# A change to a kernel

A Trainium2 kernel in raw Bass. Each change is traced through the code before it is run; then its result is given, and at the end why.

## The inputs

The reference program's inputs, by name, type and shape:

~~~text
x: float32 [32, 64, 256]
ctx_512: float32 [32, 1601, 64]
L0_xattn_Wq: float32 [256, 256]
L0_xattn_Wkv_expand: float32 [512, 64]
L0_xattn_Wout: float32 [256, 256]
L0_attn_w_gate: float32 [2048, 256]
L0_attn_g_gate: float32 [256]
L0_attn_w_down: float32 [256, 1024]
L0_attn_g_down: float32 [1024]
L0_ffn_gate_w: float32 [16, 256]
L0_ffn_w_gate: float32 [16, 176, 256]
L0_ffn_w_up: float32 [16, 176, 256]
L0_ffn_w_down: float32 [16, 256, 176]
~~~

## The kernel

This version passes the check below. Parts that the changes do not touch are left out, as marked.

~~~python
from contextlib import ExitStack
import numpy as np
import concourse.bass as bass
from concourse import mybir
P = 128
F32 = mybir.dt.float32
F32R = mybir.dt.float32r
BF16 = mybir.dt.bfloat16
ALU = mybir.AluOpType
ACT = mybir.ActivationFunctionType
AX = mybir.AxisListType
B, S, D = 32, 64, 256
SKV, L = 1601, 64
NH = 16
HD = D // NH
INNER = 1024
E, FE, TOPK = 16, 176, 6
T = B * S
NT = T // P
NP = NT // 2
DC = D // P
EPS = 1e-5
ROUND = 1.5 * 2.0 ** 23
MASKED = -1.0e30
HPC = P // HD
HPR = 64 // HD
NCH = E * FE // P
GT = 512
# ... lines 29 to 32 left out
class Bufs:
    def __init__(self, nc, ctx):
        self.nc, self.ctx = nc, ctx
    def sb(self, name, shape, dt=F32):
        return self.ctx.enter_context(self.nc.sbuf_tensor(name, shape, dt))
    def ps(self, name, shape, dt=F32):
        return self.ctx.enter_context(self.nc.psum_tensor(name, shape, dt))
    def sem(self, name):
        return self.ctx.enter_context(self.nc.semaphore(name))
class Hold:
    def __init__(self, eng, sem):
        self.eng, self.sem = eng, sem
    def __call__(self):
        self.eng.nop().then_inc(self.sem, 1)
# ... lines 47 to 56 stand in the diff
    for n in range(first, end):
        nc.vector.bn_aggr(k.row_mv[:, n, :], k.xstats[:, n, :]).then_inc(k.row_mv_ready, 1)
def row_inv_std(nc, k, pool, part):
    first, end = ROW_PARTS[part]
    pool.wait_ge(k.row_mv_ready, end)
    nc.gpsimd.tensor_scalar(k.row_less[:, first:end], k.row_mv[:, first:end, 0], -1.0, 0.0, ALU.mult, ALU.add)
    nc.gpsimd.tensor_scalar(k.row_veps[:, first:end], k.row_mv[:, first:end, 1], EPS, None, ALU.add
                            ).then_inc(k.row_veps_ready, 1)
    pool.wait_ge(k.row_veps_ready, part + 1)
    nc.gpsimd.tensor_tensor(k.row_rstd[:, first:end], k.row_veps[:, first:end], k.minus_half[:, first:end], ALU.pow
                            ).then_inc(k.row_rstd_ready, 1)
# ... lines 68 to 170 stand in the diff
    for n in range(2 * j, 2 * j + 2):
        nc.vector.bn_aggr(k.in_mv[:, n, :], k.xstats[:, n, :]).then_inc(k.in_mv_ready, 1)
def input_rows(nc, k, pool, j):
    cols = slice(2 * j, 2 * j + 2)
# ... lines 175 to 186 left out
    for n in range(2 * j, 2 * j + 2):
        pool.wait_ge(k.centred, n + 1)
        nc.gpsimd.tensor_tensor(k.xg[:, n, :], k.xg[:, n, :], k.g_in[:, :], ALU.mult).then_inc(k.xg_ready, 1)
def input_tops(nc, k, dve, j):
    cols = slice(2 * j, 2 * j + 2)
# ... lines 192 to 194 left out
def input_scales(nc, k, dve, part):
    first, end = INPUT_PARTS[part]
    cols = slice(first, end)
    top, clipped, inverse = (k.top[:, n, cols] for n in range(3))
    step = [6 * part]
    def in_turn(ins):
        ins.then_inc(k.scale_step, 1)
        step[0] += 1
        dve.wait_ge(k.scale_step, step[0])
# ... lines 204 to 207 left out
    in_turn(nc.vector.tensor_scalar(k.dq[:, cols], clipped, k.wmean[:, 0:1], 1.0 / 127.0, ALU.mult, ALU.mult))
    in_turn(nc.vector.reciprocal(inverse, clipped))
    in_turn(nc.vector.tensor_tensor(k.rscale[:, cols], inverse, k.in_norm[:, cols], ALU.mult))
# ... lines 211 to 217 stand in the diff
        h = b.sb("h", [P, 2, D])
        cpair = b.sb("cpair", [P, 2, 2, L])
# ... lines 220 to 227 left out
        prob = b.sb("prob", [P, 4, HPC * S])
        pT = b.sb("pT", [P, 2, 4, P])
        rinv = b.sb("rinv", [P, NH // 2, 2])
# ... lines 231 to 237 stand in the diff
        R2 = b.ps("R2", [P, DC, W2])
# ... lines 239 to 244 stand in the diff
            "q", "qsb", "k", "ksb", "kbd", "v", "vbd"))
        s_score, s_mx, s_sub, s_prob, s_pT, s_pTsb, s_at, s_rinv, s_norm = (b.sem("a_" + n) for n in (
            "score", "mx", "sub", "prob", "pT", "pTsb", "at", "rinv", "norm"))
# ... lines 248 to 257 stand in the diff
                sp.dma_start(k.g_in[:, :], g_gate.unsqueeze(0).to_broadcast([P, D])).then_inc(k.bit_loaded, 16)
                sp.dma_start(k.g_hid[:, :], g_down.unsqueeze(0).to_broadcast([P, INNER])).then_inc(k.bit_loaded, 16)
            @block.vector
            def _(dve):
                def low_h(i):
                    need(dve, s_hThi, i + 1)
                    need(dve, s_q, i)
                    nc.vector.tensor_tensor(hT_lo[:, :, :], R0[:, :, :], hT_hi[:, :, :].bitcast(F32),
                                            ALU.subtract).then_inc(s_hTlo, 1)
                def low_c(i):
                    need(dve, s_cThi, i + 1)
                    rows = cst[L:2 * L, i % 2, :, :, :]
                    cT = R1[L:2 * L, 0, :].rearrange("p (b s) -> p b s", b=4).unsqueeze(2).to_broadcast([L, 4, 2, S])
                    nc.vector.tensor_tensor(rows, cT, rows.bitcast(F32), ALU.subtract).then_inc(s_cTlo, 1)
                def shifted(j, u):
# ... lines 273 to 279 left out
                    nc.vector.tensor_tensor(sub[:, r, :, :], sc, mx[:, r, :].unsqueeze(2).to_broadcast([P, HPC, S]),
                                            ALU.subtract).then_inc(s_sub, 1)
                def normed(j, t):
                    need(dve, s_at, 4 * j + 2 * t + 2)
                    need(dve, s_norm, 2 * j + t)
                    nc.vector.reciprocal(rinv[:, :, :], psO[:, :, 2 * HD:2 * HD + 2]).then_inc(s_rinv, 1)
                    need(dve, s_rinv, 2 * j + t + 1)
                    need(dve, s_oT, j)
                    nc.vector.tensor_tensor(
                        o[:, t, :].rearrange("p (g a d) -> p g a d", g=NH // 2, a=2),
                        psO[:, :, 0:2 * HD].rearrange("p g (a d) -> p g a d", a=2),
                        rinv[:, :, :].unsqueeze(3).to_broadcast([P, NH // 2, 2, HD]), ALU.mult).then_inc(s_norm, 1)
                def out_low(j):
                    need(dve, s_oThi, j + 1)
                    nc.vector.tensor_tensor(oT_lo[:, :, :], R2[:, :, :], oT_hi[:, :, :].bitcast(F32),
                                            ALU.subtract).then_inc(s_oTlo, 1)
                def residual(j):
                    need(dve, s_out, j + 1)
                    nc.vector.tensor_tensor(k.x[:, 2 * j:2 * j + 2, :], R2[:, :, :], k.x[:, 2 * j:2 * j + 2, :],
                                            ALU.add).then_inc(s_x1, 1)
# ... lines 300 to 309 stand in the diff
                for i in range(NP + 3):
                    one, two, three, four = i < NP, 0 < i <= NP, 1 < i <= NP + 1, i > 2
                    if four:
                        residual(i - 3)
                    if one:
# ... lines 315 to 321 stand in the diff
                    if 0 <= i - 3 < EARLY_PAIRS:
# ... lines 323 to 327 left out
                    if 0 <= i - 4 < EARLY_PAIRS:
# ... lines 329 to 334 stand in the diff
                        out_low(i - 2)
# ... lines 336 to 348 stand in the diff
                    need(pool, s_hT, i)
                    for t in range(2):
                        n = 2 * i + t
                        nc.gpsimd.tensor_scalar(h[:, t, :], k.x[:, n, :], k.row_less[:, n:n + 1],
                                                k.row_rstd[:, n:n + 1], ALU.add, ALU.mult).then_inc(s_h, 1)
                def keys(i):
                    need(pool, s_ksb, i + 1)
                    need(pool, s_score, 2 * (i - 1))
                    for hh in range(HPR):
                        nc.gpsimd.tensor_scalar(kbd[:, i % 2, :, hh, :], k_sb[:, :, :], k.headmask[:, hh:hh + 1], 1.0,
                                                ALU.mult, ALU.mult).then_inc(s_kbd, 1)
                def ternary(j, n):
                    part = (slice(None), slice(4 * j, 4 * j + 4), slice(None)) if n == 0 else \
# ... lines 362 to 366 left out
                    nc.gpsimd.tensor_scalar(w, w, wrec[:, n:n + 1], ROUND, ALU.mult, ALU.add).then_inc(s_tern, 1)
                    pool.wait_ge(s_tern, first + 1)
# ... lines 369 to 378 stand in the diff
                        if i == 0:
                            row_inv_std(nc, k, pool, 1)
# ... lines 381 to 391 stand in the diff
                        input_rows(nc, k, pool, i - 3)
                    if i in TERNARY_TURNS:
                        for n in range(2):
# ... lines 395 to 401 stand in the diff
                    nc.scalar.activation(hT_hi[:, :, :], R0[:, :, :], ACT.Copy).then_inc(s_hThi, 1)
# ... lines 403 to 405 left out
                    nc.scalar.activation(cst[:, i % 2, :, :, :], cT, ACT.Copy).then_inc(s_cThi, 1)
                def queries(i):
                    need(act, s_q, i + 1)
                    need(act, s_score, 2 * (i - 1))
                    nc.scalar.activation(q_sb[:, i % 2, :, :], R2[:, :, :], ACT.Copy).then_inc(s_qsb, 1)
                def keys(i):
                    need(act, s_k, i + 1)
                    need(act, s_kbd, HPR * i)
                    nc.scalar.activation(k_sb[:, :, :], R0[:, :, :], ACT.Copy).then_inc(s_ksb, 1)
                def exps(j, u):
# ... lines 416 to 418 left out
                    nc.scalar.activation(prob[:, u, :].rearrange("p (h s) -> p h s", h=HPC), sub[:, u % 2, :, :],
                                         ACT.Exp, scale=float(HD) ** -0.5).then_inc(s_prob, 1)
                def probs_out(j, u):
# ... lines 422 to 424 left out
                    nc.scalar.activation(pT[:, u % 2, :, :], psT[u % 2][:, :, :], ACT.Copy).then_inc(s_pTsb, 1)
# ... lines 426 to 431 stand in the diff
                            k.vbd[rows, j % 2, 2 * half:2 * half + 2, :, head * HD:(head + 1) * HD],
                            R1[rows, :, :].rearrange("p b (g a d) -> p b g a d", g=NH // 2, a=2)[:, :, :, head, :],
                            ACT.Copy)
                    last.then_inc(s_vbd, 1)
                def out_high(j):
# ... lines 437 to 456 stand in the diff
                        probs_out(i - 2, 2)
                        probs_out(i - 2, 3)
                    if two:
                        exps(i - 1, 1)
# ... lines 461 to 466 stand in the diff
                        out_high(i - 2)
                    if two:
# ... lines 469 to 476 stand in the diff
                    for c, (lh, ll, rh, rl) in enumerate(parts):
                        nc.tensor.matmul(out, ll, rh, start=(c == 0), stop=False)
# ... lines 479 to 484 stand in the diff
                        need(pe, s_h, 2 * i + t + 1)
                        for c in range(DC):
                            last = nc.tensor.transpose(R0[:, c, t * P:(t + 1) * P], h[:, t, c * P:(c + 1) * P],
                                                       k.ident[:, :])
                    last.then_inc(s_hT, 1)
                    need(pe, s_vbd, 2 * (i - 1))
                    need(pe, s_ctxpair, i + 1)
                    for t in range(2):
                        last = nc.tensor.transpose(R1[:, 0, t * P:(t + 1) * P],
                                                   cpair[:, t, :, :].rearrange("p a l -> p (a l)"), k.ident[:, :])
                    last.then_inc(s_cT, 1)
# ... lines 496 to 501 stand in the diff
                                                             hT_hi[:, c, :], hT_lo[:, c, :]) for c in range(DC)])
# ... lines 503 to 508 stand in the diff
                        out = R0[:, m, :].rearrange("p (b s) -> p b s", b=4)
                        nc.tensor.matmul(out, k.wkvT_lo[:, cols], c, start=True, stop=False)
                        last = nc.tensor.matmul(out, k.wkvT_hi[:, cols], c, start=False, stop=True)
# ... lines 512 to 522 left out
                def scores(j, t):
                    if t == 0:
# ... lines 525 to 530 stand in the diff
                                         skip_group_check=True)
                    for m in range(DC):
                        for bb in range(2):
                            for r in range(2):
                                tok = slice(t * P + bb * S, t * P + (bb + 1) * S)
                                rows = slice(r * 64, (r + 1) * 64)
                                out = psS[r][bb * S:(bb + 1) * S, m * HPR * S:(m + 1) * HPR * S]
                                last = nc.tensor.matmul(out.rearrange("p (h s) -> p h s", h=HPR),
                                                        q_sb[rows, j % 2, m, tok], kbd[rows, j % 2, m, :, tok],
                                                        start=False, stop=True, skip_group_check=True)
# ... lines 541 to 546 stand in the diff
                        last = nc.tensor.transpose(psT[u % 2][:, hp, :], prob[:, u, hp * P:(hp + 1) * P],
                                                   k.ident[:, :])
# ... lines 549 to 574 left out
                def project(j):
                    need(pe, s_oTlo, j + 1)
                    for t in range(2):
                        tok = slice(t * P, (t + 1) * P)
# ... lines 579 to 584 stand in the diff
                        probs_transposed(i - 2, 0)
# ... lines 586 to 592 stand in the diff
                    if three:
                        attend(i - 2, 0)
                        attend(i - 2, 1)
                        probs_transposed(i - 2, 2)
                        probs_transposed(i - 2, 3)
                    if one:
                        queries(i)
# ... lines 600 to 607 stand in the diff
                    if three:
# ... lines 609 to 619 stand in the diff
        xr = b.sb("xr", [P, 2, D])
# ... lines 621 to 634 left out
        psQ = b.ps("psQ", [P, DC, P])
        psH = b.ps("psH", [P, IC, P])
        psD = b.ps("psD", [P, D])
        (s_round, s_wT, s_wTsb, s_wTact, s_xr, s_qT, s_qTsb, s_gate, s_v, s_silu, s_hid, s_ssq, s_hg) = (
            b.sem("b_" + n) for n in ("round", "wT", "wTsb", "wTact", "xr", "qT", "qTsb", "gate", "v", "silu", "hid",
                                      "ssq", "hg"))
# ... lines 641 to 647 left out
        with nc.Block() as block:
            @block.sync
            def _(sp):
                sp.dma_start(k.gw[:, :], k.gate_w).then_inc(k.gw_loaded, 16)
                for u in range(W_RING):
                    load_unit(sp, k, u)
            @block.vector
            def _(dve):
# ... lines 656 to 741 left out
            def _(pool):
                for j in (6, 7):
                    input_rows(nc, k, pool, j)
                def gained(n):
                    need(pool, s_hid, n + 1)
                    need(pool, s_hr, n - 1)
                    nc.gpsimd.tensor_tensor(hg[:, n % 2, :], hid[:, n % 2, :], k.g_hid[:, :], ALU.mult
                                            ).then_inc(s_hg, 1)
                def inv_rms(n):
                    par = n % 2
                    need(pool, s_ssq, n + 1)
                    need(pool, s_hscale, n - 1)
                    nc.gpsimd.tensor_scalar(rms[:, par, 0:1], ssq[:, par:par + 1], 1.0 / INNER, EPS, ALU.mult,
                                            ALU.add).then_inc(s_meansq, 1)
                    need(pool, s_meansq, n + 1)
                    nc.gpsimd.tensor_tensor(rms[:, par, 1:2], rms[:, par, 0:1], k.minus_half[:, 0:1],
                                            ALU.pow).then_inc(s_rms, 1)
                def hidden_dequant(n):
                    need(pool, s_clip, n + 1)
                    need(pool, s_x2, n - 3)
                    nc.gpsimd.tensor_scalar(dqh[:, n % 4:n % 4 + 1], hsmall[:, n % 2, 1:2], k.wmean[:, 1:2],
                                            1.0 / 127.0, ALU.mult, ALU.mult).then_inc(s_dqh, 1)
                for n in range(NT + 1):
                    if n < NT:
                        gained(n)
                        inv_rms(n)
                    if n > 0:
                        hidden_dequant(n - 1)
            @block.scalar
            def _(act):
# ... lines 772 to 778 left out
                def squares(n):
# ... lines 780 to 782 left out
                    nc.scalar.activation(hsq[:, :], hid[:, n % 2, :], ACT.Square,
                                         accum_out=ssq[:, n % 2:n % 2 + 1]).then_inc(s_ssq, 1)
# ... lines 785 to 811 left out
            def _(pe):
# ... lines 813 to 875 left out
W_RING = 4
W_UNITS = [(m, j) for j in range(NCH // 2) for m in range(3)]
def unit_sources(k, u):
    m, j = W_UNITS[u]
    first, end = 2 * P * j, 2 * P * (j + 1)
    if m < 2:
        rows = k.expert_w[m].rearrange("e f d -> (e f) d")[first:end, :]
# ... lines 883 to 892 left out
    for cols, src in unit_sources(k, u):
# ... lines 894 to 896 left out
def moe_stage(nc, k):
    with ExitStack() as ctx:
        b = Bufs(nc, ctx)
        tiles = GT // P
# ... lines 901 to 908 left out
        gwT_hi, gwT_lo = (b.sb(f"gwT_{p}", [P, DC, E], F32R) for p in ("hi", "lo"))
# ... lines 910 to 923 left out
        psT = b.ps("psT", [P, 2, D])
# ... lines 925 to 932 left out
        (s_lgT, s_lgTsb, s_lg, s_lgsb, s_ex, s_step, s_share, s_cwT, s_wT, s_whi, s_wlo) = (
            b.sem("r_" + n) for n in (
                "lgTd", "lgTsb", "lg", "lgsb", "exd", "step", "shared", "cwTd", "wT", "whi", "wlo"))
# ... lines 936 to 943 left out
        landed, count = [], [0] * W_RING
# ... lines 945 to 947 left out
        def targets(u):
            m, j = W_UNITS[u]
            if m < 2:
                cols = slice(2 * P * j, 2 * P * (j + 1))
# ... lines 952 to 964 left out
        with nc.Block() as block:
            @block.sync
            def _(sp):
# ... lines 968 to 1010 left out
            def _(pool):
                x2_v, out_v = k.x2_dram, k.out_v
                def row(i):
                    n = 2 * i
                    if i == 2:
                        pool.wait_ge(k.x2_spilled, 16)
                    nc.gpsimd.tensor_scalar(h_rows(i, 0), k.x[:, n, :], k.mv[:, n, 0:1], rstd[:, n:n + 1],
                                            ALU.subtract, ALU.mult).then_inc(s_h0, 1)
                for part, cols in enumerate((slice(0, 2), slice(2, NT))):
                    nc.gpsimd.tensor_scalar(veps[:, cols], k.mv[:, cols, 1], EPS, None, ALU.add).then_inc(s_pool, 1)
                    pool.wait_ge(s_pool, part + 1)
                    nc.gpsimd.tensor_tensor(rstd[:, cols], veps[:, cols], k.minus_half[:, cols], ALU.pow
                                            ).then_inc(s_rstd, 1)
                    pool.wait_ge(s_rstd, part + 1)
                    if part == 0:
                        row(0)
                for i in range(1, NP):
                    row(i)
                pool.wait_ge(s_hT, 6)
                pool.dma_start(res[:, :, :], x2_v[:, 0:tiles, :]).then_inc(s_res, 16)
                with pool.Fori(0, NG - 1) as g:
                    pool.wait_ge(s_out, seen(2 * g + 2))
                    pool.dma_start(out_v[:, bass.ds(tiles * g, tiles), :], res[:, :, :]).then_inc(k.stored, 16)
                    pool.wait_ge(k.stored, 16 * g + 16)
                    pool.dma_start(res[:, :, :], x2_v[:, bass.ds(tiles * g + tiles, tiles), :]).then_inc(s_res, 16)
            @block.tensor
            def _(pe):
# ... lines 1038 to 1055 left out
                def shares(u):
# ... lines 1057 to 1059 left out
                    ps = psW[(u + 1) % 2][0:E, :, :].rearrange("p t d -> p (t d)")
# ... lines 1061 to 1063 left out
                def rows(i):
# ... lines 1065 to 1073 left out
                def logits(i):
# ... lines 1075 to 1078 left out
                    cols = slice(i * 2 * P, (i + 1) * 2 * P)
# ... lines 1080 to 1094 left out
                def front(g, s):
                    n = g * NCH + s
                    rows = slice(s * P, (s + 1) * P)
# ... lines 1098 to 1109 left out
                def back(n, s, g):
# ... lines 1111 to 1113 left out
                    for m in range(DC):
                        cols = slice(m * P, (m + 1) * P)
# ... lines 1116 to 1174 left out
            def _(act):
# ... lines 1176 to 1248 left out
            def _(dve):
                credit(dve, s_t, s_a, s_alo, s_out)
                def low_weights(u):
                    hi, lo = targets(u)
# ... lines 1253 to 1261 left out
                step = [0]
                def in_turn(ins):
                    ins.then_inc(s_step, 1)
                    step[0] += 1
# ... lines 1266 to 1308 left out
                def output(g, half):
                    dve.wait_ge(s_T, 2 * g + half + 1)
                    dve.wait_ge(s_res, 16 * g + 16)
                    rows = res[:, 2 * half:2 * half + 2, :]
# ... lines 1313 to 1319 left out
                for i in range(NP + 1):
# ... lines 1321 to 1324 left out
                    if i < NP:
                        cols = slice(i * 2 * P, (i + 1) * 2 * P)
# ... lines 1327 to 1373 left out
def build(nc, x, ctx_in, Wq, Wkv, Wout, w_gate, g_gate, w_down, g_down, gate_w, e_gate, e_up, e_down, out):
    k = Kept()
    with ExitStack() as ctx:
        b = Bufs(nc, ctx)
        k.ident = b.sb("ident", [P, P])
        k.x = b.sb("x_tok", [P, NT, D])
        k.w_stage = [b.sb(f"w_stage{n}", [P, 2, 2 * P]) for n in range(W_RING)]
        k.w_loaded = [b.sem(f"w_loaded{n}") for n in range(W_RING)]
        k.gw = b.sb("gw", [E, D])
        k.gw_loaded = b.sem("gw_loaded")
# ... lines 1384 to 1391 stand in the diff
        k.last_stored = b.sem("last_stored")
        with ExitStack() as xctx:
            xb = Bufs(nc, xctx)
            k.identb = xb.sb("identb", [P, P], BF16)
            k.xstats = xb.sb("x_stats", [P, NT, 6])
            k.ones = xb.sb("ones", [P, P])
            k.wg_nat = xb.sb("wg_nat", [P, 2 * INNER // P, D])
            k.wd_nat = xb.sb("wd_nat", [P, DC, INNER])
# ... lines 1400 to 1402 left out
            k.wgq = xb.sb("wgq", [P, 2 * INNER // P, D], BF16)
            k.wdq = xb.sb("wdq", [P, DC, INNER], BF16)
            k.wmean = xb.sb("wmean", [P, 2])
# ... lines 1406 to 1413 left out
            (k.in_stats, k.in_mv_ready, k.in_less_ready, k.in_tmp_ready, k.centred, k.in_norm_ready, k.xg_ready,
             k.top_ready, k.scale_step) = (xb.sem("in_" + n) for n in (
                 "stats", "mvd", "lessd", "tmpd", "centred", "normd", "xgd", "topd", "scale_step"))
            with ExitStack() as actx:
                a = Bufs(nc, actx)
                k.ctx = a.sb("ctx_tok", [P, NT, L])
                k.causal = a.sb("causal", [P, HPC, S], BF16)
                k.headmask = a.sb("headmask", [P, HPR])
# ... lines 1422 to 1425 left out
                k.row_stats_ready, k.row_mv_ready, k.row_veps_ready, k.row_rstd_ready = (
                    a.sem("row_" + n) for n in ("statd", "mvd", "vepsd", "rstdd"))
                k.vbd = a.sb("vbd", [P, 2, 4, NH // 2, 2 * HD + 2])
# ... lines 1429 to 1436 stand in the diff
                k.wdT = a.sb("wdT", [P, IC, D], BF16)
# ... lines 1438 to 1440 left out
        k.h_hi, k.h_lo = (b.sb(f"h3T_{p}", [P, DC, T], F32R) for p in ("hi", "lo"))
# ... lines 1442 to 1444 left out
        k.cw_stored = [b.sem(f"cw_stored{g}") for g in range(NG)]
# ... lines 1446 to 1464 left out
~~~

## The check

Each version is built for the chip and then run in the instruction-level simulator with its race detector on. The run must end, and the outputs must be finite and agree with the reference within bounds. A version can fail by a data race, a semaphore race, a deadlock, NaN or inf, wrong values, a read of memory that it has not written, or a refusal by the build. The simulator fills memory that was never written with NaN and refuses most reads of bytes that still belong to an earlier tile.

## Change 1, to the kernel above

~~~diff
--- before.py
+++ after.py
@@ -47,10 +47,10 @@
 def credit(eng, *sems):
     for s in sems:
         eng.nop().then_inc(s, 1)
-ROW_PARTS = ((0, 2), (2, 4), (4, NT))
+ROW_PARTS = ((0, 2), (2, 4), (4, 8), (8, NT))
 def row_statistics(nc, k, dve, part):
     first, end = ROW_PARTS[part]
-    dve.wait_ge(k.x_loaded[min(part, 1)], 16)
+    dve.wait_ge(k.x_loaded[min(part, 2)], 16)
     for n in range(first, end):
         nc.vector.bn_stats(k.xstats[:, n, :], k.x[:, n, :]).then_inc(k.row_stats_ready, 1)
     dve.wait_ge(k.row_stats_ready, end)
@@ -68,103 +68,9 @@
 def need(eng, sem, count):
     if count > 0:
         eng.wait_ge(sem, count)
-def setup_stage(nc, k, Wq, Wkv, Wout, x, ctx_in):
-    with ExitStack() as ctx:
-        b = Bufs(nc, ctx)
-        wq = b.sb("wq_nat", [P, DC, D])
-        wkv = b.sb("wkv_nat", [P, 2 * D // P, 2, L])
-        wo = b.sb("wo_nat", [P, DC, D])
-        psQ = b.ps("psWq", [P, DC, D])
-        psO = b.ps("psWo", [P, DC, D])
-        psKV = b.ps("psWkv", [2 * L, 2 * D])
-        zeroed = b.sem("zeroed")
-        ident_ready = b.sem("ident_ready")
-        minus_half_ready = b.sem("minus_half_ready")
-        vbd_zeroed = b.sem("vbd_zeroed")
-        w_loaded = [b.sem(f"w_loaded_{name}") for name in ("q", "o", "kv")]
-        wT_ready = b.sem("wT_ready")
-        wT_hi_ready = b.sem("wT_hi_ready")
-        with nc.Block() as block:
-            @block.sync
-            def _(sp):
-                x_v = x.rearrange("b s d -> (b s) d").rearrange("(n p) d -> p n d", p=P)
-                sp.dma_start(k.x[:, 0:2, :], x_v[:, 0:2, :]).then_inc(k.x_loaded[0], 16)
-                sp.dma_start(wq[:, :, :], Wq.rearrange("(c p) i -> p c i", p=P)).then_inc(w_loaded[0], 16)
-                sp.dma_start(wo[:, :, :], Wout.rearrange("(c p) i -> p c i", p=P)).then_inc(w_loaded[1], 16)
-                for dup in range(2):
-                    sp.dma_start(wkv[:, :, dup, :], Wkv.rearrange("(c p) i -> p c i", p=P)).then_inc(w_loaded[2], 16)
-                sp.dma_start(k.x[:, 2:NT, :], x_v[:, 2:NT, :]).then_inc(k.x_loaded[1], 16)
-            @block.gpsimd
-            def _(pool):
-                step = [0]
-                def in_turn(ins):
-                    ins.then_inc(zeroed, 1)
-                    step[0] += 1
-                    pool.wait_ge(zeroed, step[0])
-                in_turn(nc.gpsimd.memset(k.ident[:, :], 0.0))
-                nc.gpsimd.affine_select(out=k.ident[:, :], in_=k.ident[:, :], compare_op=ALU.not_equal, fill=1.0,
-                                        base=0, pattern=[[-1, P]], channel_multiplier=1).then_inc(ident_ready, 1)
-                pool.wait_ge(ident_ready, 1)
-                in_turn(nc.gpsimd.memset(k.causal[:, :, :], 0.0))
-                for half in range(2):
-                    rows = k.causal[half * S:(half + 1) * S, :, :]
-                    in_turn(nc.gpsimd.affine_select(out=rows, in_=rows, compare_op=ALU.is_ge, fill=MASKED, base=0,
-                                                    pattern=[[0, HPC], [-1, S]], channel_multiplier=1))
-                in_turn(nc.gpsimd.memset(k.headmask[:, :], 1.0))
-                for half in range(2):
-                    rows = k.headmask[half * 64:(half + 1) * 64, :]
-                    in_turn(nc.gpsimd.affine_select(out=rows, in_=rows, compare_op=ALU.is_ge, fill=0.0, base=0,
-                                                    pattern=[[-HD, HPR]], channel_multiplier=1))
-                    in_turn(nc.gpsimd.affine_select(out=rows, in_=rows, compare_op=ALU.is_ge, fill=0.0, base=HD - 1,
-                                                    pattern=[[HD, HPR]], channel_multiplier=-1))
-                pool.wait_ge(minus_half_ready, 1)
-                row_inv_std(nc, k, pool, 0)
-            @block.scalar
-            def _(act):
-                ctx_v = ctx_in.rearrange("(n b) s l -> b s n l", b=2)
-                nc.scalar.preload_act_table(ACT.Exp)
-                for half in range(2):
-                    act.dma_start(k.ctx[half * S:(half + 1) * S, :, :], ctx_v[half, 0:S, :, :]
-                                  ).then_inc(k.ctx_loaded, 16)
-                act.wait_ge(wT_ready, 1)
-                nc.scalar.activation(k.wqT_hi[:, :, :], psQ[:, :, :], ACT.Copy).then_inc(wT_hi_ready, 1)
-                act.wait_ge(wT_ready, 2)
-                nc.scalar.activation(k.woT_hi[:, :, :], psO[:, :, :], ACT.Copy).then_inc(wT_hi_ready, 1)
-                act.wait_ge(wT_ready, 3)
-                nc.scalar.activation(k.wkvT_hi[:, :], psKV[:, :], ACT.Copy).then_inc(wT_hi_ready, 1)
-            @block.vector
-            def _(dve):
-                nc.vector.memset(k.minus_half[:, :], -0.5).then_inc(minus_half_ready, 1)
-                nc.vector.memset(k.wkvT_lo[L:2 * L, :].bitcast(F32), 0.0)
-                nc.vector.memset(k.vbd[:, :, :, :, :], 0.0).then_inc(vbd_zeroed, 1)
-                dve.wait_ge(vbd_zeroed, 1)
-                for head in range(2):
-                    nc.vector.memset(k.vbd[head * S:(head + 1) * S, :, :, :, 2 * HD + head:2 * HD + head + 1], 1.0)
-                nc.vector.memset(k.ones[:, :], 1.0)
-                dve.wait_ge(ident_ready, 1)
-                nc.vector.tensor_copy(k.identb[:, :], k.ident[:, :])
-                row_statistics(nc, k, dve, 0)
-                for n, (lo, ps, hi) in enumerate(((k.wqT_lo[:, :, :], psQ[:, :, :], k.wqT_hi[:, :, :]),
-                                                  (k.woT_lo[:, :, :], psO[:, :, :], k.woT_hi[:, :, :]),
-                                                  (k.wkvT_lo[0:L, :], psKV[0:L, :], k.wkvT_hi[0:L, :]))):
-                    dve.wait_ge(wT_hi_ready, n + 1)
-                    nc.vector.tensor_tensor(lo, ps, hi.bitcast(F32), ALU.subtract)
-            @block.tensor
-            def _(pe):
-                pe.wait_ge(ident_ready, 1)
-                for w, ps, loaded in ((wq, psQ, w_loaded[0]), (wo, psO, w_loaded[1])):
-                    pe.wait_ge(loaded, 16)
-                    for oc in range(DC):
-                        for ic in range(DC):
-                            last = nc.tensor.transpose(ps[:, ic, oc * P:(oc + 1) * P], w[:, oc, ic * P:(ic + 1) * P],
-                                                       k.ident[:, :])
-                    last.then_inc(wT_ready, 1)
-                pe.wait_ge(w_loaded[2], 32)
-                for oc in range(2 * D // P):
-                    last = nc.tensor.transpose(psKV[:, oc * P:(oc + 1) * P],
-                                               wkv[:, oc, :, :].rearrange("p a i -> p (a i)"), k.ident[:, :])
-                last.then_inc(wT_ready, 1)
+CTX_FIRST = 4
 INPUT_PARTS = ((0, 8), (8, 12), (12, NT))
+WEIGHT_PARTS = 4
 EARLY_PAIRS = 6
 def input_moments(nc, k, dve, j):
     need(dve, k.in_stats, 2 * j + 2)
@@ -211,7 +117,7 @@
     in_turn(nc.vector.tensor_scalar(k.rscale[:, cols], k.rscale[:, cols], 127.0, None, ALU.mult))
 def at(t3, n, count=1):
     return t3[:, n:n + count, :] if isinstance(n, int) else t3[:, bass.ds(n, count), :]
-def attention_stage(nc, k):
+def attention_stage(nc, k, Wq, Wkv, Wout, x, ctx_in):
     with ExitStack() as ctx:
         b = Bufs(nc, ctx)
         W2 = 2 * P
@@ -231,7 +137,10 @@
         o = b.sb("o_tok", [P, 2, D])
         oT_hi = b.sb("oT_hi", [P, DC, W2], F32R)
         oT_lo = b.sb("oT_lo", [P, DC, W2], F32R)
-        asum = b.sb("asum", [P, 2])
+        asum = b.sb("asum", [P, WEIGHT_PARTS, 2])
+        wq = b.sb("wq_nat", [P, DC, D])
+        wo = b.sb("wo_nat", [P, DC, D])
+        wkv = b.sb("wkv_nat", [P, 2 * D // P, 2, L])
         wrec = b.sb("wrec", [P, 2])
         R0 = b.ps("R0", [P, DC, W2])
         R1 = b.ps("R1", [P, 2, D])
@@ -239,6 +148,9 @@
         psS = [b.ps(f"psS{r}", [P, 512]) for r in range(2)]
         psT = [b.ps(f"psT{u}", [P, 4, P]) for u in range(2)]
         psO = b.ps("psO", [P, NH // 2, 2 * HD + 2])
+        psMean = psT[0][:, 0, 0:2]
+        psWq, psWo = (psS[n][:, :].rearrange("p (c o) -> p c o", c=DC) for n in range(2))
+        psWkv = psT[0][:, :, :].rearrange("p c t -> p (c t)")
         s_h, s_ctxpair, s_hT, s_cT, s_hThi, s_hTlo, s_cThi, s_cTlo = (b.sem("a_" + n) for n in (
             "h", "ctxpair", "hT", "cT", "hThi", "hTlo", "cThi", "cTlo"))
         s_q, s_qsb, s_k, s_ksb, s_kbd, s_v, s_vbd = (b.sem("a_" + n) for n in (
@@ -248,10 +160,23 @@
         s_oT, s_oThi, s_oTlo, s_out, s_x1 = (b.sem("a_" + n) for n in ("oT", "oThi", "oTlo", "out", "x1"))
         s_asum, s_wsum, s_wmean, s_wrec, s_tern = (b.sem("a_" + n) for n in (
             "asum", "wsum", "wmean", "wrec", "tern"))
-        TERNARY_TURNS = (2, 5, 8, 9)
+        TERNARY_TURNS = (5, 7, 8, 9)
+        zeroed, ident_ready, minus_half_ready, vbd_zeroed, vbd_ready, identb_ready, masks_ready = (
+            b.sem("s_" + n) for n in (
+                "zeroed", "ident", "minus_half", "vbd_zeroed", "vbd", "identb", "masks"))
+        w_loaded = [b.sem(f"s_w_loaded_{name}") for name in ("q", "kv", "o")]
+        s_wT, s_wThi, s_wTlo = (b.sem("s_" + n) for n in ("wT", "wThi", "wTlo"))
         with nc.Block() as block:
             @block.sync
             def _(sp):
+                x_v = x.rearrange("b s d -> (b s) d").rearrange("(n p) d -> p n d", p=P)
+                sp.dma_start(k.x[:, 0:2, :], x_v[:, 0:2, :]).then_inc(k.x_loaded[0], 16)
+                sp.dma_start(wq[:, :, :], Wq.rearrange("(c p) i -> p c i", p=P)).then_inc(w_loaded[0], 16)
+                for dup in range(2):
+                    sp.dma_start(wkv[:, :, dup, :], Wkv.rearrange("(c p) i -> p c i", p=P)).then_inc(w_loaded[1], 16)
+                sp.dma_start(k.x[:, 2:4, :], x_v[:, 2:4, :]).then_inc(k.x_loaded[1], 16)
+                sp.dma_start(wo[:, :, :], Wout.rearrange("(c p) i -> p c i", p=P)).then_inc(w_loaded[2], 16)
+                sp.dma_start(k.x[:, 4:NT, :], x_v[:, 4:NT, :]).then_inc(k.x_loaded[2], 16)
                 w_gate, w_down, g_gate, g_down = k.bit_weights
                 sp.dma_start(k.wg_nat[:, :, :], w_gate.rearrange("(c p) i -> p c i", p=P)).then_inc(k.bit_loaded, 16)
                 sp.dma_start(k.wd_nat[:, :, :], w_down.rearrange("(c p) i -> p c i", p=P)).then_inc(k.bit_loaded, 16)
@@ -300,10 +225,28 @@
                     need(dve, s_x1, j + 1)
                     for n in range(2 * j, 2 * j + 2):
                         nc.vector.bn_stats(k.xstats[:, n, :], k.x[:, n, :]).then_inc(k.in_stats, 1)
+                def weight_low(n):
+                    lo, ps, hi = ((k.wqT_lo[:, :, :], psWq, k.wqT_hi[:, :, :]),
+                                  (k.wkvT_lo[0:L, :], psWkv[0:L, :], k.wkvT_hi[0:L, :]),
+                                  (k.woT_lo[:, :, :], psWo, k.woT_hi[:, :, :]))[n]
+                    dve.wait_ge(s_wThi, n + 1)
+                    nc.vector.tensor_tensor(lo, ps, hi.bitcast(F32), ALU.subtract).then_inc(s_wTlo, 1)
+                nc.vector.memset(k.minus_half[:, :], -0.5).then_inc(minus_half_ready, 1)
+                nc.vector.memset(k.wkvT_lo[L:2 * L, :].bitcast(F32), 0.0)
+                nc.vector.memset(k.vbd[:, :, :, :, :], 0.0).then_inc(vbd_zeroed, 1)
+                row_statistics(nc, k, dve, 0)
+                dve.wait_ge(ident_ready, 1)
+                nc.vector.tensor_copy(k.identb[:, :], k.ident[:, :]).then_inc(identb_ready, 1)
+                nc.vector.memset(k.ones[:, :], 1.0).then_inc(identb_ready, 1)
+                dve.wait_ge(vbd_zeroed, 1)
+                for head in range(2):
+                    nc.vector.memset(k.vbd[head * S:(head + 1) * S, :, :, :, 2 * HD + head:2 * HD + head + 1], 1.0
+                                     ).then_inc(vbd_ready, 1)
+                weight_low(0)
                 def weight_means():
                     need(dve, s_wsum, 1)
                     for n, count in enumerate((2 * INNER * D, D * INNER)):
-                        nc.vector.tensor_scalar(k.wmean[:, n:n + 1], psT[0][:, 0, n:n + 1], 1.0 / count, 1e-5, ALU.mult,
+                        nc.vector.tensor_scalar(k.wmean[:, n:n + 1], psMean[:, n:n + 1], 1.0 / count, 1e-5, ALU.mult,
                                                 ALU.max).then_inc(s_wmean, 1)
                     need(dve, s_wmean, 2)
                     nc.vector.reciprocal(wrec[:, :], k.wmean[:, :]).then_inc(s_wrec, 1)
@@ -315,7 +258,9 @@
                         low_h(i)
                         low_c(i)
                     if i == 0:
+                        weight_low(1)
                         row_statistics(nc, k, dve, 1)
+                        weight_low(2)
                         row_statistics(nc, k, dve, 2)
                     if two:
                         shifted(i - 1, 0)
@@ -329,6 +274,8 @@
                         input_tops(nc, k, dve, i - 4)
                     if three:
                         normed(i - 2, 1)
+                    if i == 4:
+                        weight_means()
                     if two:
                         shifted(i - 1, 2)
                     if three:
@@ -336,13 +283,15 @@
                     if two:
                         shifted(i - 1, 3)
                     if i == 1:
-                        weight_means()
+                        row_statistics(nc, k, dve, 3)
                     if i in (7, 9):
                         input_scales(nc, k, dve, (i - 7) // 2)
             @block.gpsimd
             def _(pool):
                 def context(i):
                     need(pool, s_cT, i)
+                    if 2 * i == CTX_FIRST:
+                        pool.wait_ge(k.ctx_loaded[1], 32)
                     nc.gpsimd.tensor_copy(cpair[:, :, :, :], k.ctx[:, 2 * i:2 * i + 2, :].unsqueeze(2).to_broadcast(
                         [P, 2, 2, L])).then_inc(s_ctxpair, 1)
                 def normalised(i):
@@ -369,10 +318,33 @@
                     nc.gpsimd.tensor_scalar(w, w, -ROUND, 1.0, ALU.add, ALU.mult).then_inc(s_tern, 1)
                     pool.wait_ge(s_tern, first + 2)
                     nc.gpsimd.tensor_scalar(q, w, 1.0, -1.0, ALU.min, ALU.max).then_inc(s_tern, 1)
-                pool.wait_ge(k.ctx_loaded, 32)
-                context(0)
+                step = [0]
+                def in_turn(ins):
+                    ins.then_inc(zeroed, 1)
+                    step[0] += 1
+                    pool.wait_ge(zeroed, step[0])
+                in_turn(nc.gpsimd.memset(k.ident[:, :], 0.0))
+                nc.gpsimd.affine_select(out=k.ident[:, :], in_=k.ident[:, :], compare_op=ALU.not_equal, fill=1.0,
+                                        base=0, pattern=[[-1, P]], channel_multiplier=1).then_inc(ident_ready, 1)
+                in_turn(nc.gpsimd.memset(k.headmask[:, :], 1.0))
+                for half in range(2):
+                    rows = k.headmask[half * 64:(half + 1) * 64, :]
+                    in_turn(nc.gpsimd.affine_select(out=rows, in_=rows, compare_op=ALU.is_ge, fill=0.0, base=0,
+                                                    pattern=[[-HD, HPR]], channel_multiplier=1))
+                    in_turn(nc.gpsimd.affine_select(out=rows, in_=rows, compare_op=ALU.is_ge, fill=0.0, base=HD - 1,
+                                                    pattern=[[HD, HPR]], channel_multiplier=-1))
+                in_turn(nc.gpsimd.memset(k.causal[:, :, :], 0.0))
+                for half in range(2):
+                    rows = k.causal[half * S:(half + 1) * S, :, :]
+                    in_turn(nc.gpsimd.affine_select(out=rows, in_=rows, compare_op=ALU.is_ge, fill=MASKED, base=0,
+                                                    pattern=[[0, HPC], [-1, S]], channel_multiplier=1))
+                credit(pool, masks_ready)
+                pool.wait_ge(minus_half_ready, 1)
+                row_inv_std(nc, k, pool, 0)
                 need(pool, k.row_rstd_ready, 1)
                 normalised(0)
+                pool.wait_ge(k.ctx_loaded[0], 32)
+                context(0)
                 for i in range(NP + 2):
                     if i + 1 < NP:
                         context(i + 1)
@@ -381,11 +353,13 @@
                             need(pool, k.row_rstd_ready, 2)
                         if i == 1:
                             need(pool, k.row_rstd_ready, 3)
+                        if i == 3:
+                            need(pool, k.row_rstd_ready, 4)
                         normalised(i + 1)
                     if i < NP:
                         keys(i)
-                    if i == 0:
-                        row_inv_std(nc, k, pool, 2)
+                    if i in (0, 2):
+                        row_inv_std(nc, k, pool, 2 + i // 2)
                     if i == 3:
                         pool.wait_ge(k.bit_loaded, 64)
                     if 0 <= i - 3 < EARLY_PAIRS:
@@ -395,7 +369,16 @@
                             ternary(TERNARY_TURNS.index(i), n)
             @block.scalar
             def _(act):
+                ctx_v = ctx_in.rearrange("(n b) s l -> b s n l", b=2)
+                for part, tiles in enumerate((slice(0, CTX_FIRST), slice(CTX_FIRST, NT))):
+                    for half in range(2):
+                        act.dma_start(k.ctx[half * S:(half + 1) * S, tiles, :], ctx_v[half, 0:S, tiles, :]
+                                      ).then_inc(k.ctx_loaded[part], 16)
                 nc.scalar.preload_act_table(ACT.Exp)
+                def weight_high(n):
+                    act.wait_ge(s_wT, n + 1)
+                    hi, ps = ((k.wqT_hi[:, :, :], psWq), (k.wkvT_hi[:, :], psWkv), (k.woT_hi[:, :, :], psWo))[n]
+                    nc.scalar.activation(hi, ps, ACT.Copy).then_inc(s_wThi, 1)
                 def high_parts(i):
                     need(act, s_hT, i + 1)
                     need(act, s_q, i)
@@ -426,6 +409,8 @@
                 def values(j, half):
                     need(act, s_v, 2 * j + half + 1)
                     need(act, s_at, 4 * (j - 1))
+                    if j < 2:
+                        act.wait_ge(vbd_ready, 2)
                     for head in range(2):
                         rows = slice(head * S, (head + 1) * S)
                         last = nc.scalar.activation(
@@ -437,20 +422,23 @@
                     need(act, s_oT, j + 1)
                     need(act, s_out, j)
                     nc.scalar.activation(oT_hi[:, :, :], R2[:, :, :], ACT.Copy).then_inc(s_oThi, 1)
-                def weight_sums(n):
+                def weight_sums(part):
                     act.wait_ge(k.bit_loaded, 64)
-                    w, scratch = ((k.wg_nat, k.wgq), (k.wd_nat, k.wdq))[n]
-                    nc.scalar.activation(scratch[:, :, :], w[:, :, :], ACT.Abs,
-                                         accum_out=asum[:, n:n + 1]).then_inc(s_asum, 1)
+                    rows, cols = slice(4 * part, 4 * part + 4), slice(2 * P * part, 2 * P * (part + 1))
+                    for n, (w, scratch) in enumerate(((k.wg_nat[:, rows, :], k.wgq[:, rows, :]),
+                                                      (k.wd_nat[:, :, cols], k.wdq[:, :, cols]))):
+                        nc.scalar.activation(scratch, w, ACT.Abs, accum_out=asum[:, part, n:n + 1]).then_inc(s_asum, 1)
                 for i in range(NP + 2):
                     one, two, three = i < NP, 0 < i <= NP, i > 1
                     if three:
                         probs_out(i - 2, 0)
                         probs_out(i - 2, 1)
+                    if i == 0:
+                        weight_high(0)
                     if one:
                         high_parts(i)
-                    if i == 1:
-                        weight_sums(0)
+                    if i == 0:
+                        weight_high(1)
                     if two:
                         exps(i - 1, 0)
                     if three:
@@ -461,6 +449,8 @@
                     if one:
                         queries(i)
                         keys(i)
+                    if i in (2, 3):
+                        weight_sums(2 * i - 4)
                     if two:
                         values(i - 1, 0)
                     if three:
@@ -469,8 +459,10 @@
                         values(i - 1, 1)
                         exps(i - 1, 2)
                         exps(i - 1, 3)
-                    if i == 1:
-                        weight_sums(1)
+                    if i == 0:
+                        weight_high(2)
+                    if i in (2, 3):
+                        weight_sums(2 * i - 3)
             @block.tensor
             def _(pe):
                 def three_products(out, parts):
@@ -479,6 +471,19 @@
                         nc.tensor.matmul(out, lh, rl, start=False, stop=False)
                         last = nc.tensor.matmul(out, lh, rh, start=False, stop=(c == len(parts) - 1))
                     return last
+                def weight_turned(n):
+                    w, ps = ((wq, psWq), (wkv, psWkv), (wo, psWo))[n]
+                    pe.wait_ge(w_loaded[n], (16, 32, 16)[n])
+                    if n == 1:
+                        for oc in range(2 * D // P):
+                            last = nc.tensor.transpose(ps[:, oc * P:(oc + 1) * P],
+                                                       w[:, oc, :, :].rearrange("p a i -> p (a i)"), k.ident[:, :])
+                    else:
+                        for oc in range(DC):
+                            for ic in range(DC):
+                                last = nc.tensor.transpose(ps[:, ic, oc * P:(oc + 1) * P],
+                                                           w[:, oc, ic * P:(ic + 1) * P], k.ident[:, :])
+                    last.then_inc(s_wT, 1)
                 def transposes(i):
                     need(pe, s_ksb, i)
                     for t in range(2):
@@ -496,6 +501,8 @@
                 def queries(i):
                     need(pe, s_hTlo, i + 1)
                     need(pe, s_x1, i - 2)
+                    if i == 0:
+                        pe.wait_ge(s_wTlo, 1)
                     for m in range(DC):
                         cols = slice(m * P, (m + 1) * P)
                         last = three_products(R2[:, m, :], [(k.wqT_hi[:, c, cols], k.wqT_lo[:, c, cols],
@@ -503,6 +510,8 @@
                     last.then_inc(s_q, 1)
                 def keys(i):
                     need(pe, s_cTlo, i + 1)
+                    if i == 0:
+                        pe.wait_ge(s_wTlo, 2)
                     c = cst[:, i % 2, :, 0, :]
                     for m in range(DC):
                         cols = slice(m * P, (m + 1) * P)
@@ -525,6 +534,10 @@
                         need(pe, s_qsb, j + 1)
                         need(pe, s_kbd, HPR * (j + 1))
                     need(pe, s_sub, 4 * j + 2 * t)
+                    if j == 0 and t == 0:
+                        pe.wait_ge(s_wTlo, 3)
+                        pe.wait_ge(identb_ready, 2)
+                        pe.wait_ge(masks_ready, 1)
                     for r in range(2):
                         nc.tensor.matmul(psS[r][:, :], k.identb[:, :],
                                          k.causal[:, :, :].rearrange("p h s -> p (h s)"), start=True, stop=True,
@@ -541,6 +554,8 @@
                     last.then_inc(s_score, 1)
                 def probs_transposed(j, u):
                     n = 4 * j + u
+                    if n == 12:
+                        pe.wait_ge(s_wmean, 2)
                     need(pe, s_prob, n + 1)
                     need(pe, s_pTsb, n - 1)
                     for hp in range(4):
@@ -579,6 +594,10 @@
                         last = three_products(R2[:, t, :], [(oT_hi[:, c, tok], oT_lo[:, c, tok], k.woT_hi[:, c, :],
                                                              k.woT_lo[:, c, :]) for c in range(DC)])
                     last.then_inc(s_out, 1)
+                pe.wait_ge(ident_ready, 1)
+                weight_turned(0)
+                transposes(0)
+                weight_turned(1)
                 for i in range(NP + 3):
                     one, two, three, four = i < NP, 0 < i <= NP, 1 < i <= NP + 1, i > 2
                     if three:
@@ -586,7 +605,7 @@
                         probs_transposed(i - 2, 1)
                     if four:
                         project(i - 3)
-                    if one:
+                    if one and i > 0:
                         transposes(i)
                     if two:
                         scores(i - 1, 0)
@@ -600,8 +619,17 @@
                     if three:
                         attend(i - 2, 2)
                         attend(i - 2, 3)
+                    if i == 4:
+                        pe.wait_ge(s_asum, 2 * WEIGHT_PARTS)
+                        pe.wait_ge(s_pTsb, 4 * (i - 1))
+                        for part in range(WEIGHT_PARTS):
+                            last = nc.tensor.matmul(psMean, k.ones[:, :], asum[:, part, :], start=(part == 0),
+                                                    stop=(part == WEIGHT_PARTS - 1))
+                        last.then_inc(s_wsum, 1)
                     if one:
                         keys(i)
+                    if i == 0:
+                        weight_turned(2)
                     if two:
                         values(i - 1, 0)
                         scores(i - 1, 1)
@@ -609,11 +637,6 @@
                         out_transposed(i - 2)
                     if two:
                         values(i - 1, 1)
-                    if i == 1:
-                        pe.wait_ge(s_asum, 2)
-                        nc.tensor.matmul(psT[0][:, 0, 0:2], k.ones[:, :], asum[:, :], start=True, stop=True
-                                         ).then_inc(s_wsum, 1)
-                        pe.wait_ge(s_wmean, 2)
 def bitlinear_stage(nc, k):
     with ExitStack() as ctx:
         b = Bufs(nc, ctx)
@@ -1384,8 +1407,8 @@
         k.gate_w, k.expert_w = gate_w, (e_gate, e_up, e_down)
         k.mv = b.sb("x_mv", [P, NT, 2])
         k.minus_half = b.sb("minus_half", [P, NT])
-        k.x_loaded = [b.sem(f"x_loaded{n}") for n in range(2)]
-        k.ctx_loaded = b.sem("ctx_loaded")
+        k.x_loaded = [b.sem(f"x_loaded{n}") for n in range(3)]
+        k.ctx_loaded = [b.sem(f"ctx_loaded{n}") for n in range(2)]
         k.bit_loaded = b.sem("bit_loaded")
         k.x2_spilled = b.sem("x2_spilled")
         k.stored = b.sem("stored")
@@ -1429,8 +1452,7 @@
                 k.wqT_hi, k.wqT_lo = (a.sb(f"wqT_{p}", [P, DC, D], F32R) for p in ("hi", "lo"))
                 k.woT_hi, k.woT_lo = (a.sb(f"woT_{p}", [P, DC, D], F32R) for p in ("hi", "lo"))
                 k.wkvT_hi, k.wkvT_lo = (a.sb(f"wkvT_{p}", [2 * L, 2 * D], F32R) for p in ("hi", "lo"))
-                setup_stage(nc, k, Wq, Wkv, Wout, x, ctx_in)
-                attention_stage(nc, k)
+                attention_stage(nc, k, Wq, Wkv, Wout, x, ctx_in)
             with ExitStack() as bctx:
                 a = Bufs(nc, bctx)
                 k.wgT = a.sb("wgT", [P, DC, 2 * INNER], BF16)
~~~

### Trace

1. The diff, in order.
   - `ROW_PARTS` gains a fourth part. Part waits use `x_loaded[min(part, 2)]`.
   - `setup_stage` and its block end go. `CTX_FIRST=4` and `WEIGHT_PARTS=4` arrive.
   - `attention_stage` gains `wq`, `wo`, `wkv` (2 KiB per partition each) and a larger `asum`. PSUM views: `psWq`=psS[0], `psWo`=psS[1], `psWkv`=psT[0], `psMean`=psT[0][:,0,0:2].
   - New semaphores are `zeroed`..`masks_ready`, `w_loaded`, `s_wT`, `s_wThi`, `s_wTlo`. Ternary turns become (5,7,8,9).
   - SP loads x in three parts and the weights. DVE takes the memsets, `weight_low` and a later `weight_means`. Pool takes the masks and split context waits. ACT takes the ctx DMAs, `weight_high` and four-part `weight_sums`. PE takes `weight_turned`, an early `transposes(0)` and the mean at i=4.

2. Row parts. Part 1 covers tiles 2,3 with `x_loaded[1]`, loaded by `k.x[:, 2:4, :]`. Parts 2 and 3 cover 4..15 with `x_loaded[2]`, loaded by `k.x[:, 4:NT, :]`. Each semaphore gets one DMA, so 16 means landed. Pool at i=0 asks rstd 2 for tiles 2,3. At i=1 it asks 3 for tiles 4,5, and tiles 6,7 at i=2 are in the same part. At i=3 it asks 4 for tiles 8,9. The counts 1..4 come from `row_inv_std` parts 0, 1, 2 (i=0) and 3 (i=2). All tiles match.

3. Space. The views add no PSUM: R0, R1, R2, two psS, two psT and psO (272 fp32) take eight banks as before. SBUF grows about 6 KiB. The total includes unseen allocations and cannot be formed exactly; the visible large buffers come to roughly 165 KiB of the 208 KiB usable.

4. Startup by hand.
   - Pool: ident, headmask, causal, then waits `minus_half_ready` and row_mv 2.
   - DVE: three memsets and `row_statistics(0)` come before its `ident_ready` wait, so Pool is served. It then reaches `weight_low(0)`, waiting s_wThi 1.
   - PE: ident, `weight_turned(0)` gives s_wT 1, then `transposes(0)` needs h and ctxpair 1, both from Pool after rstd 1 and `ctx_loaded[0]` 32.
   - ACT: `weight_high(0)` on s_wT 1, `high_parts(0)`, `weight_high(1)` on s_wT 2 (PE after `transposes(0)`).
   - DVE: `low_h(0)`, `low_c(0)`, then `weight_low(1)` gives s_wTlo 2.
   - PE: `queries(0)` needs s_wTlo 1, `keys(0)` needs 2, then `weight_turned(2)` gives s_wT 3.
   - ACT: `queries(0)`, `keys(0)`, then `weight_high(2)`. DVE then passes `weight_low(2)`.
   Could `weight_low(2)` stall part 1 statistics that Pool needs? Part 1 stands before it, and nothing PE needs for `weight_turned(2)` comes after it. No cycle.

5. Part 2 and 3 statistics. Pool at i=0 waits row_mv 8 after `keys(0)`; DVE supplies it at the end of its i=0 after `weight_low(2)`, which never needs Pool i=1. Part 3 is issued by DVE after `shifted(0, 3)` in i=1, which needs `scores(0,1)`; those use kbd from Pool's i=0. PE reaches `scores(0,1)` after `queries(1)` and `keys(1)`, whose inputs are h and ctxpair of pair 1, also Pool i=0. Pool asks for 16 at i=2, so it is not the blocker.

6. PSUM sharing at startup. `weight_low(n)` waits s_wThi n+1, so ACT and DVE never read one bank together here. psS[0], psS[1] and psT[0] are next written by `scores(0,0)` and `probs_transposed(0,·)`. The first has `pe.wait_ge(s_wTlo, 3)`, and the second comes later on PE. R0 in `keys(0)` overwrites hT only after `queries(0)` waited `s_hTlo` 1; ACT's read precedes that through `s_hThi`.

7. Removed block end: who covers each producer?
   - `k.wqT`, `k.wkvT`, `k.woT`: s_wTlo 1, 2, 3.
   - `identb`, `ones`: `identb_ready` 2 at the first scores; `causal`: `masks_ready`.
   - `headmask`: Pool's own `in_turn` wait.
   - `vbd` zeros and ones columns: `vbd_ready` 2 before ACT's `values` for j=0 and 1, then s_vbd towards PE.
   - `minus_half`: `minus_half_ready`.
   The zero half `wkvT_lo[L:2L]` carries no increment of its own. Is it ordered before `keys(0)`? The Trainium skill gives VectorE a strict FIFO queue. The following vbd memset increments `vbd_zeroed`, which DVE waits on before `weight_low` signals PE; the same reliance on in-order completion appears in ACT's `last.then_inc(s_vbd, 1)`. It closes on that model, with a small residue.

8. `credit(pool, masks_ready)` increments from a nop. The Trainium skill says a nop's increment is no completion signal. Here the last causal `affine_select` goes through `in_turn`, whose `pool.wait_ge(zeroed, step[0])` precedes the nop, so its write has completed.

9. Context. `context(2)` reads tiles 4,5; 2*2 equals `CTX_FIRST`, so it waits `ctx_loaded[1]` 32. `context(0)` waits `[0]` 32. Each has two DMAs and waits their full sum.

10. Weight sums. i=2 runs parts 0 and 1; i=3 runs 2 and 3. Rows 0-3..12-15 of 16 and columns 0..1024 by 256 cover both weights once. Eight increments match `2 * WEIGHT_PARTS`. ACT waits `bit_loaded` 64 itself. The scratch is overwritten by ternary, first turn 5; the lines holding its start are left out, though `wrec` depends on all the sums.

11. The mean at PE i=4 writes psT[0]. Before it, `probs_transposed(2,0..3)` are n=8..11; `s_pTsb` 12 says ACT has copied them all. ACT reaches `probs_out(2, 3)` before its later i=4 keys, so no dependence on PE's `keys(4)`. DVE waits s_wsum after `normed(2, 1)`, which needs `attend(2,3)`, issued by PE before the mean. PE's two waits need no further DVE work, so DVE cannot be holding them. Next psT[0] write is n=12, `probs_transposed(3, 0)`, guarded by `pe.wait_ge(s_wmean, 2)`; both DVE reads have finished. Accumulation runs start on part 0, stop on part 3, nothing else in that bank between.

12. Users of the mean. `input_scales` runs at i=7 on DVE, past i=4. Pool's turn 5 needs the reciprocal from DVE i=4, which does not wait on Pool's turn 5. The last turn, 9, is NP+1, inside `range(NP + 2)`.

13. Operand legality. Weight transposes are fp32, each a 128 by 128 block within one bank. `weight_low` has one PSUM input and one SBUF input, with partitions from 0. Pool touches only SBUF. Abs, Copy and Exp are existing functions.

14. Weighing. No missing order, cycle or count error was found. The riskiest new access is the mean's use of psT[0] amid probability transposes, closed by `pe.wait_ge(s_pTsb, 4 * (i - 1))` before it and the n==12 wait after. The residue is the uncounted zero memset and unseen lines. The forecast is a pass.

Verdict before the run: it passes the check (chance of passing: 85 in 100).

### Result

The version passed the check. It also gave the right result on a Trainium2 chip.

## Why change 1 passed

A near version failed with a data race:

~~~text
PsumBankConflict: PSUM bank conflict (core 0): PE WRITE(psO) and the earlier DVE READ(psO) both use PSUM bank 7, partitions 0-31, and nothing orders them: the earlier instruction is DVE instruction #112 and engine PE is only synchronized with DVE instructions through #110.
Prior Instruction I-281 : DVE TensorScalarPtr out=[dt.float32@wmean_set+1:[[2, 128], [1, 1]]] in=[dt.float32@psO_set+511:[[512, 128], [1, 1]], 0.000003814697265625, 0.00001] op0=AluOpType.mult reverse0=False op1=AluOpType.max reverse1=False apply_transpose=False is_tensor_scalar_addr=False is_scalar_tensor_tensor=False is_tensor_tensor_scan=False negate_second_output=False  update:S[a_wmean]++1
[cut]
~~~

From that version to this one:

~~~diff
--- before.py
+++ after.py
@@ -148,7 +148,6 @@
         psS = [b.ps(f"psS{r}", [P, 512]) for r in range(2)]
         psT = [b.ps(f"psT{u}", [P, 4, P]) for u in range(2)]
-        psRow = b.ps("psO", [P, 512])
-        psO = psRow[:, 0:(NH // 2) * (2 * HD + 2)].rearrange("p (g d) -> p g d", g=NH // 2)
-        psMean = psRow[:, 510:512]
+        psO = b.ps("psO", [P, NH // 2, 2 * HD + 2])
+        psMean = psT[0][:, 0, 0:2]
         psWq, psWo = (psS[n][:, :].rearrange("p (c o) -> p c o", c=DC) for n in range(2))
         psWkv = psT[0][:, :, :].rearrange("p c t -> p (c t)")
@@ -276,4 +275,6 @@
                     if three:
                         normed(i - 2, 1)
+                    if i == 4:
+                        weight_means()
                     if two:
                         shifted(i - 1, 2)
@@ -284,6 +285,4 @@
                     if i == 1:
                         row_statistics(nc, k, dve, 3)
-                    if i == 4:
-                        weight_means()
                     if i in (7, 9):
                         input_scales(nc, k, dve, (i - 7) // 2)
@@ -556,4 +555,6 @@
                 def probs_transposed(j, u):
                     n = 4 * j + u
+                    if n == 12:
+                        pe.wait_ge(s_wmean, 2)
                     need(pe, s_prob, n + 1)
                     need(pe, s_pTsb, n - 1)
@@ -609,10 +610,4 @@
                     if two:
                         scores(i - 1, 0)
-                    if i == 4:
-                        pe.wait_ge(s_asum, 2 * WEIGHT_PARTS)
-                        for part in range(WEIGHT_PARTS):
-                            last = nc.tensor.matmul(psMean, k.ones[:, :], asum[:, part, :], start=(part == 0),
-                                                    stop=(part == WEIGHT_PARTS - 1))
-                        last.then_inc(s_wsum, 1)
                     if three:
                         attend(i - 2, 0)
@@ -625,4 +620,11 @@
                         attend(i - 2, 2)
                         attend(i - 2, 3)
+                    if i == 4:
+                        pe.wait_ge(s_asum, 2 * WEIGHT_PARTS)
+                        pe.wait_ge(s_pTsb, 4 * (i - 1))
+                        for part in range(WEIGHT_PARTS):
+                            last = nc.tensor.matmul(psMean, k.ones[:, :], asum[:, part, :], start=(part == 0),
+                                                    stop=(part == WEIGHT_PARTS - 1))
+                        last.then_inc(s_wsum, 1)
                     if one:
                         keys(i)
~~~

The easiest place to break was the mean's loan of a PSUM bank. PE writes `psMean`, now `psT[0][:, 0, 0:2]`, at i=4 and DVE reads it in `weight_means`. Before the write, `pe.wait_ge(s_pTsb, 4 * (i - 1))` waits for 12, so ACT has copied transposes 0 to 11 out. The next PE write to psT[0] is n=12, and `if n == 12: pe.wait_ge(s_wmean, 2)` holds it until both DVE reads have incremented.

The near version put `psMean` at `psRow[:, 510:512]`, in psO's bank, and had no PE wait on `s_wmean`. The message names the second read: `psO_set+511` with output `wmean_set+1`, DVE #112, while PE was synchronized only through #110. The unordered PE write is likely the first `attend(3, ...)`, since `normed(2, 1)` before the read already waits for all of pair 2's attends. psO's data takes 272 columns, so columns 510 and 511 share none of it.

The deciding rule is the message's bank rule, which the Trainium skill also states: accesses by two engines to one bank and quadrant must be ordered, even at disjoint addresses. Moving `weight_means` before `shifted(i - 1, 2)` also lets the reads finish sooner.

The trace in hindsight. The forecast was right. Step 11 decided it: `s_pTsb` 12 before the mean, `s_wmean` 2 before n=12, and no cycle, because DVE's `normed(2, 1)` needs from PE only work that PE issued before the mean. Step 3's "roughly 165 KiB" is a guess over allocations partly left out. Step 10 left the start of `ternary` open. Step 7's doubt about the uncounted memset of `wkvT_lo[L:2L]` is settled for this run: the checker and the chip run both accepted it. The build also settles the space doubt of step 3.

To carry over. When a small matmul result borrows a PSUM bank from another buffer, check that the bank's earlier reader has finished before the write and that the next writer waits for the last borrowed read, by bank and not by column.
